# A change to a kernel

A Trainium2 kernel in raw Bass. Each change is traced through the code before it is run; then its result is given, and at the end why.

## The inputs

From the reference program:

~~~python
kernel_name = 'mk_hybrid_d1_jaxref_r8_73b810'
~~~

The reference program's inputs, by name, type and shape:

~~~text
L0_attn_a_x: float32 [8, 512, 128]
L0_attn_a_in_proj_w: float32 [4, 384, 128]
L0_attn_a_in_proj_b: float32 [4, 384]
L0_attn_a_out_proj_w: float32 [4, 128, 128]
L0_attn_a_out_proj_b: float32 [4, 128]
L0_attn_a_ffn1_w: float32 [4, 512, 128]
L0_attn_a_ffn1_b: float32 [4, 512]
L0_attn_a_ffn2_w: float32 [4, 128, 512]
L0_attn_a_ffn2_b: float32 [4, 128]
L0_attn_a_ln1_w: float32 [4, 128]
L0_attn_a_ln1_b: float32 [4, 128]
L0_attn_a_ln2_w: float32 [4, 128]
L0_attn_a_ln2_b: float32 [4, 128]
L0_attn_a_final_w: float32 [128]
L0_attn_a_final_b: float32 [128]
L0_attn_b_W_q: float32 [128, 128]
L0_attn_b_W_k: float32 [128, 128]
L0_attn_b_W_v: float32 [128, 128]
L0_attn_b_W_o: float32 [128, 128]
L0_ffn_centroids: float32 [8, 128]
L0_ffn_Wp: float32 [128, 128]
L0_ffn_bp: float32 [128]
L0_ffn_W1: float32 [8, 128, 512]
L0_ffn_b1: float32 [8, 512]
L0_ffn_W2: float32 [8, 512, 128]
L0_ffn_b2: float32 [8, 128]
~~~

## The kernel

This version passes the check below. Parts that the changes do not touch are left out, as marked.

~~~python
import math
from contextlib import ExitStack
import numpy as np
import concourse.bass as bass
from concourse import mybir
F32 = mybir.dt.float32
BF16 = mybir.dt.bfloat16
ALU = mybir.AluOpType
ACT = mybir.ActivationFunctionType
AX = mybir.AxisListType
P = 128
D = 128
T = 512
TT = T // P
JOBS = 8
H, HD = 16, 8
LAYERS = 4
FT = 4
E = 8
EPS = 1e-5
NEG = -3.0e38
SHIFT = 24.0
N_CONST = 21
ONES_PAIR = float(np.array([0x3F803F80], np.uint32).view(np.float32)[0])
NPART = 3
ROW_ALIBI = NPART * NPART * HD
N_ALIBI = 12
ROW_MAX = 96
ROWS = ROW_MAX + NPART
LOADS = 2 * NPART
PAIRS = H // 2
QUADS = H // 4
CPP = 5
CHUNKS = PAIRS * CPP
CPQ = 2 * CPP
HCOLS = 1536
PCOLS = 1280
SKEW = 2 * CPP
AP_QKV, AP_BV, AP_COL, AP_N = 0, 384, 512, 516
FP_W1, FP_W2, FP_B2, FP_WO, FP_BO, FP_COL, FP_N = 0, 512, 1024, 1152, 1280, 1408, 1414
BP_N = 6 * D
MP_C, MP_WP, MP_BP, MP_B1, MP_N = 0, 8, 136, 137, 137 + 32
STREAMS = (6, 2)
GROUPS = len(STREAMS)
TILE = 256
CAPS = tuple(n * T for n in STREAMS)
GTILES = tuple((2 * n + E * (TILE - 1)) // TILE for n in CAPS)
GROWS = tuple(E * n + (k - 2 * n // TILE) * TILE for n, k in zip(CAPS, GTILES))
GBASE = (0, GROWS[0])
ETILES = sum(GTILES)
WN = 2 * FT * P + FT + D
# ... lines 52 to 58 stand in the diff
    eng.get_value_cache().nocache = True
def hybrid_kernel(nc, x, apack, fpack, final, bpack, mpack, b2e, w1e, w2e,
                  alibi, rope, out, part_scr):
    ctx = ExitStack()
    with ctx:
        def sb(name, shape, dt=F32):
            return ctx.enter_context(nc.sbuf_tensor(name, shape, dt))
        def sem(name):
            return ctx.enter_context(nc.semaphore(name))
        xs = sb("xs", [P, JOBS * TT, D])
        ident = sb("ident", [P, P])
        ident_b = sb("ident_b", [P, P], BF16)
        mask_a = sb("mask_a", [P, P], BF16)
        mask_b = sb("mask_b", [P, P], BF16)
        half = sb("half", [P, TT])
        mhalf = sb("mhalf", [P, TT])
        ones = sb("ones", [P, 1])
        ap_sb = sb("ap_sb", [P, AP_N])
        fp_sb = sb("fp_sb", [P, FP_N])
        fin_sb = sb("fin_sb", [P, 2 * D])
        bp_sb = sb("bp_sb", [P, BP_N])
        mp_sb = sb("mp_sb", [P, MP_B1])
        bqs = sb("bqs", [P, 1])
        stats = sb("stats", [P, TT, 6])
        mv = sb("mv", [P, TT, 2])
        veps = sb("veps", [P, TT])
        rstd = sb("rstd", [P, TT])
        xn = sb("xn", [P, TT, D])
        xnT = sb("xnT", [P, T])
        xnT2 = sb("xnT2", [P, T])
        qk = sb("qk", [P, 2, T])
        resid = sb("resid", [P, 2, T])
        rtmp = sb("rtmp", [P, 2, T])
        parts = sb("parts", [P, 2, NPART, T], BF16)
        QS = [sb(f"QS{i}", [P, H, T], BF16) for i in range(2)]
        KS = [sb(f"KS{i}", [P, H, T], BF16) for i in range(2)]
        V = [sb(f"V{i}", [P, TT, H, HD + 1]) for i in range(4)]
        big = sb("big", [P, 12288])
        Pq = [big[:, n * 4 * HCOLS:(n + 1) * 4 * HCOLS].rearrange("p (h c) -> p h c", h=4) for n in range(2)]
        WX = WN + 2 * D
        pack = [big[:, WX * n:WX * n + WN] for n in range(DEEP)]
        W1 = [pack[n][:, 0:FT * P] for n in range(DEEP)]
        W2 = [pack[n][:, FT * P:2 * FT * P].rearrange("p (f d) -> p f d", f=FT) for n in range(DEEP)]
        B1 = [pack[n][:, 2 * FT * P:2 * FT * P + FT] for n in range(DEEP)]
        B2 = [pack[n][:, WN - D:WN] for n in range(DEEP)]
        xrows = [big[:, WX * n + WN:WX * (n + 1)].rearrange("p (h d) -> p h d", h=2) for n in range(DEEP)]
        rest = big[:, WX * DEEP:]
        yrows = [rest[:, 2 * D * n:2 * D * (n + 1)].rearrange("p (h d) -> p h d", h=2) for n in range(3)]
        xcols = [rest[:, 768 + TILE * n:768 + TILE * (n + 1)] for n in range(2)]
        hT = [rest[:, 1280 + FT * TILE * n:1280 + FT * TILE * (n + 1)].rearrange("p (f t) -> p f t", f=FT) for n in range(2)]
        fhT = sb("fhT", [P, FT, T])
        ones_square = fhT[:, 0, 0:P]
        rope_sb = fhT
        mx = sb("mx", [P, H, 10])
        mneg = sb("mneg", [P, TT, H])
        mres = sb("mres", [P, TT, H])
        mparts = sb("mparts", [P, TT, P], BF16)
        mT = sb("mT", [NPART * H, T], BF16)
        spare = sb("spare", [P, 4])
        OT = sb("OT", [P, QUADS, T])
        rl = sb("rl", [P, H])
        attn = sb("attn", [P, TT, D])
        attnT = sb("attnT", [P, T])
# ... lines 122 to 139 left out
        before = sb("before", [P, E + 1, E])
# ... lines 141 to 253 left out
        pick_step = sem("pick_step")
        sum_step = sem("sum_step")
        weight_step = sem("weight_step")
        route_step = sem("route_step")
        route_pow = sem("route_pow")
        stored = sem("stored")
        block = ctx.enter_context(nc.Block())
        class Chain:
            def __init__(self, eng, s, n, each, k=0):
                self.eng, self.s, self.base, self.each, self.k = eng, s, n * each, each, k
            def link(self, ins, wait=True):
                ins.then_inc(self.s, 1)
                self.k += 1
                assert self.k <= self.each
                if wait:
                    self.eng.wait_ge(self.s, self.base + self.k)
            def end(self):
                assert self.k == self.each, (self.k, self.each)
        def tiles(buf, J):
            if isinstance(J, int):
                return buf[:, J * TT:(J + 1) * TT, :]
            return buf[:, bass.ds(J * TT, TT), :]
        def tile1(buf, J, t):
            if isinstance(J, int):
                return buf[:, J * TT + t, :]
            return buf[:, bass.ds(J * TT + t, 1), :].rearrange("p a d -> p (a d)")
        A_CHUNKS = [[(0, 0, 3)], [(0, 0, 2), (0, 384, 0)], [(1, 0, 3)], [(1, 0, 2), (1, 384, 0)],
                    [(0, 0, 1), (1, 256, 1)]]
        B_CHUNKS = [[(0, 0, 0)], [(0, 0, 1), (0, 384, 3)], [(1, 0, 0)], [(1, 0, 1), (1, 384, 3)],
                    [(0, 0, 2), (1, 256, 2)]]
        KT_COL = [0, 512, 1024, 896]
        def position(b, i, pos, jobs, job_a, job_b, extras):
            ja, ca = divmod((i + 1) * CHUNKS + pos + SKEW, CHUNKS)
            for what, rel, at in extras:
                if at == (pos, 0) and 0 <= i + rel < jobs:
                    what(b, i + rel)
            if 0 <= ja < jobs and job_a:
                job_a(b, ja, ca)
            if 0 <= i < jobs and job_b:
                job_b(b, i, pos)
            for what, rel, at in extras:
                if at == (pos, 1) and 0 <= i + rel < jobs:
                    what(b, i + rel)
        def order(encoder, rope, tile, finish):
            for n in range(-2 * CHUNKS, ENC * CHUNKS):
                encoder(n // CHUNKS, n % CHUNKS)
            tiles_order(0, lambda n: encoder(ENC + n // CHUNKS, n % CHUNKS), tile, finish,
                        lambda n: rope(-2 + n // CHUNKS, n % CHUNKS))
            for n in range(-2 * CHUNKS + 2 * GTILES[1] - HEAD_LAG, JOBS * CHUNKS):
                rope(n // CHUNKS, n % CHUNKS)
            tiles_order(1, lambda n: rope(JOBS + n // CHUNKS, n % CHUNKS), tile, finish, None)
        def tiles_order(round_, tail, tile, finish, head):
            p = 0
            for h in range(2 * ETILES):
                while p < min(2 * CHUNKS, TAIL_LEAD + TAIL_RATE * h):
                    tail(p)
                    p += 1
                tile(round_, h // 2, h % 2)
                q = h - 2 * GTILES[0]
                if q >= 0:
                    finish(round_, q)
                    if head and q >= HEAD_LAG:
                        head(q - HEAD_LAG)
# ... lines 317 to 323 stand in the diff
            if isinstance(b, int):
                if b == ENC:
                    return LN_B + j
                if j < 4:
                    return [1, 3, 6, 9][j]
            return b + j + JOBS
        LN_B = JOBS + ENC
        XT_B = ENC
        def slot_loads(round_, k):
            return round_ * len(range(k, ETILES, DEEP))
        def first_of_group(S):
            return S % JOBS in (0, STREAMS[0])
        def last_of_group(S):
            return S % JOBS in (STREAMS[0] - 1, JOBS - 1)
        def group(S):
            return GROUPS * (S // JOBS) + (S % JOBS >= STREAMS[0])
        ROUTE = ENC - JOBS
        COMBINE_FROM, COMBINE_EVERY = (HEAD_LAG - 2, 7), 6
        COMBINE = {4: (-2, 25), 5: (-2, 35), 6: (-1, 10), 7: (-1, 20)}
        COMBINE_BESIDE = 4
        @block.tensor
        def _(pe):
            mm = nc.tensor.matmul
            def transposes(rows_ready, n, made):
                pe.wait_ge(rows_ready, n + 1)
                for t in range(TT):
                    last = nc.tensor.transpose(bankF[:, t * P:(t + 1) * P], xn[:, t, :], ident[:])
                last.then_inc(made, 1)
            def route_transposes(S):
                pe.wait_ge(rxn_ready, S + 1)
                if S < JOBS:
                    i = ROUTE + S + 2
                    pe.wait_ge(v_ready, min(i + 3, ENC))
                    pe.wait_ge(mT_ready, min(i + 1, ENC))
                    pe.wait_ge(gelu_done, FT * (i - 1))
                for t in range(TT):
                    last = nc.tensor.transpose(bankT[S // JOBS][:, t * P:(t + 1) * P], xnR[:, S % 2, t, :], ident[:])
                last.then_inc(rxt_made, 1)
            def route_project(S):
                pe.wait_ge(rxnT_ready, S + 1)
                mm(bankT[S // JOBS][:], mp_sb[:, MP_WP:MP_WP + D], xnT2[:], start=True, stop=True).then_inc(xp_ready, 1)
            def route_dots(S):
                pe.wait_ge(cproj_ready, 1)
                pe.wait_ge(xpT_ready, 2 * (S + 1))
                bk, sq = bankT[S // JOBS], sqT[S // JOBS]
                for t in range(TT):
                    mm(bk[:, t * 16:t * 16 + E], xpT[:, t * P:(t + 1) * P], cproj[:], start=True, stop=True)
                    last = mm(bk[:, t * 16 + E:t * 16 + E + 1], sq[:, t * P:(t + 1) * P], ones[:, 0:1],
                              start=True, stop=True)
                last.then_inc(r_ready, 1)
            def route_ranks(S):
                pe.wait_ge(sel_ready, S + 1)
                if S < JOBS:
                    i = ROUTE + S + 2
                    if i <= ENC:
                        pe.wait_ge(gelu_done, FT * i)
                    else:
                        pe.wait_ge(f_added, 2 * ENC - 1)
                first = first_of_group(S)
                ranks = bankR[:, 0:TT * E].rearrange("p (t e) -> p t e", t=TT)
                mm(ranks, lower_b[:], sel_b[:], start=True, stop=False)
                for d in range(1, TT):
                    last = mm(ranks[:, d:TT, :], ones_b[:], sel_b[:, 0:TT - d, :], start=False,
# ... lines 387 to 393 left out
            def attention(base, jobs, rope_job):
# ... lines 395 to 426 left out
                def pass_a(b, j, c):
                    pair, k = divmod(c, CPP)
                    if c % CPQ == 0:
                        pe.wait_ge(stack_loaded[pair // 2], LOADS * 16 * (b + j + 1))
# ... lines 431 to 438 left out
                    for n, (h, col, t) in enumerate(A_CHUNKS[k]):
                        hh, w = 2 * pair + h, (t + 1) * P
# ... lines 441 to 444 left out
                def pass_b(b, j, c):
                    pair, k = divmod(c, CPP)
# ... lines 447 to 451 left out
                    for n, (h, col, t) in enumerate(B_CHUNKS[k]):
                        hh, w = 2 * pair + h, T - t * P
                        last = mm(bk[:, col:col + w], K[0:ROWS, hh, t * P:(t + 1) * P], Q[0:ROWS, hh, t * P:T],
                           start=(n == 0 or b + j < CLEARED), stop=(b + j < CLEARED))
                    if b + j >= CLEARED:
# ... lines 457 to 461 left out
                def pv(b, j, g, tiles_of_keys):
                    if tiles_of_keys[0] == 0:
                        if b + j < CLEARED:
                            pe.wait_ge(future_cleared, 4 * (QUADS * (b + j) + g + 1))
                        else:
                            pe.wait_ge(exp_done, CHUNKS * (b + j) + CPQ * (g + 1))
                        if g == 0:
                            pe.wait_ge(v_ready, b + j + 1)
                        if j > 0 or g > 0:
                            pe.wait_ge(ot_done, QUADS * (b + j) + g)
                    for kt in tiles_of_keys:
                        for h in range(4):
                            last = mm(bankPV[32 * h:32 * h + HD + 1, kt * P:T], V[j % 4][:, kt, 4 * g + h, :],
                                      Pq[g % 2][:, h, KT_COL[kt]:KT_COL[kt] + T - kt * P],
                                      start=(kt == 0), stop=(kt == TT - 1))
                    if kt == TT - 1:
                        last.then_inc(pv_done, 1)
# ... lines 479 to 489 left out
                    for g in range(QUADS):
                        last = nc.tensor.transpose(bankR[:, g * P:(g + 1) * P], OT[:, g, t * P:(t + 1) * P], ident[:])
                    last.then_inc(otT_ready, 1)
                def attn_transposes(b, j):
                    pe.wait_ge(norm_done, TT * (b + j + 1))
                    for t in range(TT):
                        last = nc.tensor.transpose(bankR[:, t * P:(t + 1) * P], attn[:, t, :], ident[:])
                    last.then_inc(attnT_made, 1)
                def out_project(b, j):
                    pe.wait_ge(attnT_ready, b + j + 1)
                    if not rope_job and j % 4 == 0:
                        pe.wait_ge(fpack_loaded, 4 * (b + j) + 16)
                    wo = bp_sb[:, 5 * D:6 * D] if rope_job else fp_sb[:, FP_WO:FP_WO + D]
                    for t in range(TT):
                        last = mm(bankR[:, t * D:(t + 1) * D], attnT[:, t * P:(t + 1) * P], wo, start=True, stop=True)
                    last.then_inc(o_ready, 1)
                def max_transposes(b, j):
                    pe.wait_ge(mparts_ready, b + j + 1)
                    if j >= 2 and not rope_job:
                        pe.wait_ge(gelu_done, FT * (b + j - 1))
                    else:
                        pe.wait_ge(v_ready, b + min(j + 1, jobs - 1) + 1)
                    for t in range(TT):
                        last = nc.tensor.transpose(mT_ps[:, t * P:(t + 1) * P],
                                                   mparts[:, t, :], ident_b[:])
                    last.then_inc(mT_made, 1)
                def ffn_xt(b, j):
                    if j > ROUTE:
                        pe.wait_ge(route_step, 18 * (j - ROUTE - 1) + 1)
                    transposes(fxn_ready, b + j, fxt_ready)
                def ffn_up(b, j, ft):
                    if ft == 0:
                        pe.wait_ge(fxnT_ready, b + j + 1)
                    if ft >= 2:
                        pe.wait_ge(gelu_done, FT * (b + j) + ft - 1)
                    mm(bankG[ft][:], fp_sb[:, FP_W1 + ft * P:FP_W1 + (ft + 1) * P], xnT[:],
                       start=True, stop=True).then_inc(h_ready, 1)
                def ffn_down(b, j, t):
                    if t == 0:
                        pe.wait_ge(gelu_done, FT * (b + j + 1))
                        if j > ROUTE:
                            pe.wait_ge(slot_step, 3 * (j - ROUTE - 1) + 1)
                            if last_of_group(j - ROUTE - 1):
                                pe.wait_ge(table_step, 12 * group(j - ROUTE - 1) + 1)
                    for ft in range(FT):
                        last = mm(bankR[:, t * D:(t + 1) * D], fhT[:, ft, t * P:(t + 1) * P],
                                  fp_sb[:, FP_W2 + ft * D:FP_W2 + (ft + 1) * D],
                                  start=(ft == 0), stop=(ft == FT - 1))
                    if t == TT - 1:
                        last.then_inc(y_ready, 1)
                extras = [(xt, 2, (0, 1))]
                if rope_job:
                    extras += [(lambda b, j, k=k: project_rope(b, j, k), 2, (3 + 2 * k, 1)) for k in range(4)]
                    extras += [(project_v, 2, (12, 1))]
                else:
                    extras += [(lambda b, j, k=k: project(b, j, k), 2, (4 + 3 * k, 1)) for k in range(2)]
                    extras += [(project_v, 2, (10, 1))]
                if not rope_job:
                    extras += [(lambda b, j, ft=ft: ffn_up(b, j, ft), -1, ((26, 1), (27, 1), (30, 0), (30, 0))[ft])
                               for ft in range(FT)]
                second = ((22, 1), (23, 1), (25, 1)) if rope_job else ((30, 0),) * 3
                third = ((32, 1), (33, 1), (34, 1)) if rope_job else ((33, 1), (34, 1), (35, 1))
                for g, rel, at in ((0, 0, ((14, 1), (18, 1), (19, 1))), (1, 0, second), (2, 0, third)):
                    for n, kts in enumerate(((0,), (1,), (2, 3))):
                        extras += [(lambda b, j, g=g, kts=kts: pv(b, j, g, kts), rel, at[n])]
                for n, kts in enumerate(((0,), (1,), (2, 3))):
                    extras += [(lambda b, j, kts=kts: pv(b, j, 3, kts) if b + j < CLEARED else None, -1, (2 + n, 1)),
                               (lambda b, j, kts=kts: pv(b, j, 3, kts) if b + j >= CLEARED else None, -1, (1 + n, 1))]
                extras += [(lambda b, j, t=t: ot_transposes(b, j, t), -1, (7 + 2 * t, 1)) for t in range(TT)]
                extras += [(attn_transposes, -1, (15, 1)), (out_project, -1, (17, 1)), (max_transposes, 1, (31 if rope_job else 34, 1))]
                if not rope_job:
                    extras += [(ffn_xt, -1, (24, 1))]
                    extras += [(lambda b, j, t=t: ffn_down(b, j, t), -1, (35 + t, 1)) for t in range(TT)]
                if rope_job:
                    route = ((route_transposes, -1, 22), (route_project, -1, 23), (route_dots, -1, 25), (route_ranks, -2, 3))
                    extras += [(lambda b, j, what=what: what(JOBS + j), rel, (pos, 1)) for what, rel, pos in route]
                else:
                    route = ((route_transposes, 17), (route_project, 19), (route_dots, 22), (route_ranks, 33))
                    extras += [(lambda b, j, what=what: what(j - ROUTE) if j >= ROUTE else None, -2, (pos, 1))
                               for what, pos in route]
                return lambda i, pos: position(base, i, pos, jobs, pass_a, pass_b, extras)
            def rows_to_columns(round_, i):
                n = round_ * ETILES + i
                pe.wait_ge(w_loaded[i % DEEP], 2 * 16 * (slot_loads(round_, i % DEEP) + i // DEEP + 1))
                if i == 0:
                    jobs = ENC + round_ * JOBS
                    pe.wait_ge(a_used, CHUNKS * jobs)
                    pe.wait_ge(exp_done, CHUNKS * jobs)
                if n >= 1:
                    pe.wait_ge(exT_ready, n)
                for h in range(2):
                    last = nc.tensor.transpose(bankX[:, h * P:(h + 1) * P], xrows[i % DEEP][:, h, :], ident[:])
                last.then_inc(ex_ready, 1)
            def up(round_, i):
                n = round_ * ETILES + i
                pe.wait_ge(exT_ready, n + 1)
                for ft in range(FT):
                    if n >= 1 and ft % 2 == 0:
                        pe.wait_ge(egelu_done, FT * (n - 1) + ft + 2)
                    mm(bankH[ft // 2][:, (ft % 2) * TILE:(ft % 2 + 1) * TILE], W1[i % DEEP][:, ft * P:(ft + 1) * P],
                       xcols[n % 2], start=True, stop=True).then_inc(eh_ready, 1)
            def down(round_, i):
                n = round_ * ETILES + i
                pe.wait_ge(egelu_done, FT * (n + 1))
                if n >= 2:
                    pe.wait_ge(ey_added, n - 1)
                for h in range(2):
                    for ft in range(FT):
                        last = mm(bankY[n % 2][:, h * D:(h + 1) * D], hT[n % 2][:, ft, h * P:(h + 1) * P],
                                  W2[i % DEEP][:, ft, :], start=(ft == 0), stop=(ft == FT - 1))
                last.then_inc(ey_ready, 1)
            def tile(round_, i, half_tile):
                if half_tile == 0:
                    if i == 0:
                        rows_to_columns(round_, 0)
                    up(round_, i)
                    if i + 1 < ETILES:
                        rows_to_columns(round_, i + 1)
                else:
                    if i >= 1:
                        down(round_, i - 1)
                    if i == ETILES - 1:
                        down(round_, i)
            pe.wait_ge(const_done, N_CONST)
            pe.wait_ge(pv_clear, 1)
            pe.wait_ge(load_const, 16 * 3)
            pe.wait_ge(c_step, 1)
            mm(bankR[:, 0:E], ones_square, cn[:, 0, :], start=True, stop=True).then_inc(c_made, 1)
            order(attention(0, ENC, False), attention(ENC, JOBS, True), tile, lambda round_, q: None)
        @block.scalar
        def _(act):
            A = nc.scalar.activation
            def route_columns(S):
                act.wait_ge(rxt_made, S + 1)
                A(xnT2[:], bankT[S // JOBS][:], ACT.Copy).then_inc(rxnT_ready, 1)
            def route_squares(S):
                act.wait_ge(xp_ready, S + 1)
                bk = bankT[S // JOBS]
                A(xpT, bk[:], ACT.Identity, bias=mp_sb[:, MP_BP:MP_BP + 1]).then_inc(xpT_ready, 1)
                A(sqT[S // JOBS], bk[:], ACT.Square, bias=mp_sb[:, MP_BP:MP_BP + 1]).then_inc(xpT_ready, 1)
            def attention(base, jobs, rope_job):
                def xnt(b, j):
                    act.wait_ge(xt_ready, (XT_B + j if rope_job else b + j) + 1)
                    if not rope_job and j % 4 == 0:
                        act.wait_ge(apack_loaded, 4 * (b + j) + 16)
                    if rope_job:
                        A(xnT[:], bankF[:], ACT.Copy).then_inc(xnT_ready, 1)
                    else:
                        A(xnT[:], bankF[:], ACT.Identity, bias=ap_sb[:, AP_COL + 1:AP_COL + 2],
                          scale=ap_sb[:, AP_COL:AP_COL + 1]).then_inc(xnT_ready, 1)
                def evac_qk(b, j, k):
                    if k == 0 and j % 4 == 0:
                        A(bqs[:], ap_sb[:, AP_COL + 2:AP_COL + 3], ACT.Copy, scale=1.0 / math.sqrt(HD)).then_inc(bqs_ready, 4)
                        act.wait_ge(bqs_ready, b + j + 4)
                    act.wait_ge(proj_ready, 3 * (b + j) + k + 1)
                    if k == 0 and j >= 1:
                        act.wait_ge(p3_ready, 2 * (b + j))
                    if k == 0:
                        A(qk[:, 0, :], bankF[:], ACT.Identity, bias=bqs[:], scale=1.0 / math.sqrt(HD)).then_inc(qk_ready, 1)
                    else:
                        A(qk[:, 1, :], bankF[:], ACT.Identity,
                          bias=ap_sb[:, AP_COL + 3:AP_COL + 4]).then_inc(qk_ready, 1)
                def exps(b, j, c):
                    pair, k = divmod(c, CPP)
                    g = pair // 2
                    if c % CPQ == 0 and (j > 0 or g >= 2):
                        act.wait_ge(pv_done, QUADS * (b + j) + g - 1)
                    if c == 0 and j == 0 and rope_job:
                        for n in range(3):
                            act.wait_ge(y_stored[n], 16 * len(range(n, ETILES, 3)))
                    act.wait_ge(b_ready, CHUNKS * (b + j) + c + 1)
                    bk = bankB[c % 2]
                    h0 = 2 * (pair % 2)
                    if k < 4:
                        dst = Pq[g % 2][:, h0 + k // 2, (k % 2) * T:(k % 2) * T + T]
                        src = bk[:]
                    else:
                        dst = Pq[g % 2][:, h0:h0 + 2, 2 * T:PCOLS]
                        src = bk[:].rearrange("p (h c) -> p h c", h=2)
                    A(dst, src, ACT.Exp).then_inc(exp_done, 1)
                def evac_ot(b, j, g):
                    act.wait_ge(pv_done, QUADS * (b + j) + g + 1)
                    if g == 0 and j > 0:
                        act.wait_ge(otT_ready, TT * (b + j))
                    A(OT[:, g, :], bankPV[:], ACT.Copy).then_inc(ot_done, 1)
                def evac_attn(b, j):
                    act.wait_ge(attnT_made, b + j + 1)
                    A(attnT[:], bankR[:], ACT.Copy).then_inc(attnT_ready, 1)
                extras = [(xnt, 2, (1, 1))]
                if not rope_job:
                    extras += [(lambda b, j, k=k: evac_qk(b, j, k), 2, (5 + 3 * k, 0)) for k in range(2)]
                extras += [(lambda b, j: evac_ot(b, j, 3) if b + j >= CLEARED else None, -1, (4, 1)),
                           (lambda b, j: evac_ot(b, j, 3) if b + j < CLEARED else None, -1, (5, 1))]
                extras += [(lambda b, j, g=g, at=at: evac_ot(b, j, g), 0, (at, 1)) for g, at in enumerate((20, 26 if rope_job else 30, 35 if rope_job else 36))]
                extras += [(evac_attn, -1, (15, 1))]
                def ffn_x(b, j):
                    act.wait_ge(fxt_ready, b + j + 1)
                    A(xnT[:], bankF[:], ACT.Identity, bias=fp_sb[:, FP_COL + 1:FP_COL + 2],
                      scale=fp_sb[:, FP_COL:FP_COL + 1]).then_inc(fxnT_ready, 1)
                def ffn_gelu(b, j):
                    if j >= 1:
                        act.wait_ge(y_ready, b + j)
                    for ft in range(FT):
                        act.wait_ge(h_ready, FT * (b + j) + ft + 1)
                        A(fhT[:, ft, :], bankG[ft][:], ACT.Gelu,
                          bias=fp_sb[:, FP_COL + 2 + ft:FP_COL + 3 + ft]).then_inc(gelu_done, 1)
                if not rope_job:
                    extras += [(ffn_x, -1, (25, 1)), (ffn_gelu, -1, (27, 1))]
                if rope_job:
                    route = ((route_columns, 22), (route_squares, 24))
                    extras += [(lambda b, j, what=what: what(JOBS + j), -1, (pos, 1)) for what, pos in route]
                else:
                    route = ((route_columns, 18), (route_squares, 20))
                    extras += [(lambda b, j, what=what: what(j - ROUTE) if j >= ROUTE else None, -2, (pos, 1))
                               for what, pos in route]
                return lambda i, pos: position(base, i, pos, jobs, None, exps, extras)
            act.wait_ge(const_done, N_CONST)
            act.wait_ge(load_const, 16 * 3)
            def columns(round_, i):
                n = round_ * ETILES + i
                if i == 0:
                    act.wait_ge(pv_done, QUADS * (ENC + round_ * JOBS))
                act.wait_ge(ex_ready, n + 1)
                A(xcols[n % 2], bankX[:, 0:TILE], ACT.Copy).then_inc(exT_ready, 1)
            def tile(round_, i, half_tile):
                n = round_ * ETILES + i
                if half_tile:
                    if i + 1 < ETILES:
                        columns(round_, i + 1)
                    return
                if i == 0:
                    columns(round_, 0)
                if n >= 2:
                    act.wait_ge(ey_ready, n - 1)
                for ft in range(FT):
                    if ft % 2 == 0:
                        act.wait_ge(eh_ready, FT * n + ft + 2)
                    A(hT[n % 2][:, ft, :], bankH[ft // 2][:, (ft % 2) * TILE:(ft % 2 + 1) * TILE], ACT.Gelu,
                      bias=B1[i % DEEP][:, ft:ft + 1]).then_inc(egelu_done, 1)
            order(attention(0, ENC, False), attention(ENC, JOBS, True), tile, lambda round_, q: None)
        @block.vector
        def _(dve):
            v = nc.vector
            def ln_stats(n, J, steps=ln_step):
                ch = Chain(dve, steps, n, 3)
                for t in range(TT):
                    last = v.bn_stats(stats[:, t, :], tile1(xs, J, t))
                ch.link(last)
                v.tensor_copy(spare[:, 0:1], half[:, 0:1])
                for t in range(TT):
                    last = v.bn_aggr(mv[:, t, :], stats[:, t, :])
                ch.link(last)
                ch.link(v.tensor_scalar(veps[:], mv[:, :, 1], EPS, None, ALU.add), wait=False)
                ch.end()
            def ln_apply(n, J, power=rstd_ready, done=xn_ready, in_place=False):
                dve.wait_ge(power, n + 1)
                for t in range(TT):
                    row = tile1(xs, J, t)
# ... lines 748 to 899 left out
            def route_layernorm(S):
# ... lines 901 to 904 left out
                else:
                    dve.wait_ge(x_added, 2 * (ENC + M + 1))
# ... lines 907 to 925 left out
            def rope_ln():
                dve.wait_ge(combined, 1)
                ln_stats(ln_index(ENC, 0), 0)
                dve.wait_ge(xt_ready, XT_B)
                dve.wait_ge(fxt_ready, ENC)
                ln_apply(ln_index(ENC, 0), 0)
# ... lines 932 to 938 left out
            def attention(base, jobs, rope_job):
# ... lines 940 to 983 left out
                def take_v(b, j):
                    dve.wait_ge(proj_ready, (3 * ENC + j + 1) if rope_job else 3 * (b + j) + 3)
# ... lines 986 to 995 left out
                def maxima(b, j, c):
                    pair, k = divmod(c, CPP)
                    dve.wait_ge(a_ready, CHUNKS * (b + j) + c + 1)
                    bk = bankA[c % 3]
                    if k < 4:
                        h = 2 * pair + k // 2
                        dst = mx[:, h, 4 * (k % 2):4 * (k % 2) + 4]
                        src = bk[:].rearrange("p (n c) -> p n c", n=4)
                    else:
                        dst = mx[:, 2 * pair:2 * pair + 2, 8:10]
                        src = bk[:].rearrange("p (h n c) -> p h n c", h=2, n=2)
                    v.tensor_reduce(dst, src, axis=AX.X, op=ALU.max).then_inc(a_used, 1)
                def negate_split(b, j):
# ... lines 1009 to 1015 left out
                    if b + j < CLEARED:
# ... lines 1017 to 1142 left out
            order(attention(0, ENC, False), attention(ENC, JOBS, True), tile, finish)
        @block.gpsimd
        def _(pool):
# ... lines 1146 to 1199 left out
                fb = fin_sb[:, D:2 * D].unsqueeze(1).broadcast_to([P, TT, D])
                g.tensor_tensor(xload, xload, fb, ALU.add).then_inc(xr_biased, 1)
            def final_rows(M):
                rows = xs[:, M * TT:(M + 1) * TT, :]
                fw = fin_sb[:, 0:D].unsqueeze(1).broadcast_to([P, TT, D])
                pool.wait_ge(rfin_step, 3 * M + 1)
                g.tensor_tensor(rows, rows, fw, ALU.mult).then_inc(rfin_step, 1)
                pool.wait_ge(rfin_step, 3 * M + 2)
                pool.wait_ge(xr_biased, M + 1)
                g.tensor_tensor(rows, rows, xload, ALU.add).then_inc(rfin_step, 1)
            def route_rsqrt(n):
                pool.wait_ge(rln_step, 3 * n + 3)
                g.tensor_tensor(rrstd[:], rveps[:], mhalf[:], ALU.pow).then_inc(rrstd_ready, 1)
            def norm_root(S):
                pool.wait_ge(route_step, 18 * S + 2)
                g.tensor_tensor(s4[:, 1, :], s4[:, 0, :], half[:], ALU.pow).then_inc(route_pow, 1)
            def picked_root(S):
                pool.wait_ge(pick_step, 15 * S + 15)
                g.tensor_tensor(picks[:, 2:4, :], picks[:, 2:4, :],
                                half[:].unsqueeze(1).broadcast_to([P, 2, TT]), ALU.pow).then_inc(route_pow, 1)
            def scatter(S, places):
                if S == 0 and places[0] == 0:
                    pool.wait_ge(x_cleared, 16 * 2 * CLEARS)
                if places[0] == 0:
                    pool.wait_ge(slots_ready, S + 1)
                for c in places:
                    g.indirect_dma_start(
                        out=x_rows, out_offset=bass.IndirectOffsetOnAxis(ap=slots[:, S % JOBS, c:c + 1], axis=0),
                        in_=xnR[:, S % 2, c % TT, :], in_offset=None).then_inc(x_scattered[S % 2], 16)
            def gather(S):
                m = S % JOBS
                if first_of_group(S):
                    for n in range(3):
                        done = S // JOBS * ETILES + (GTILES[0] if m == 0 else ETILES)
                        pool.wait_ge(y_stored[n], 16 * len(range(n, done, 3)))
                if S >= 2:
                    pool.wait_ge(combined, S - 1)
                if S % 2 == 1:
                    pool.wait_ge(x_scattered[0], 16 * TT * JOBS * (S // JOBS + 1))
                    pool.wait_ge(x_scattered[1], 16 * TT * JOBS * (S // JOBS + 1))
                elif S < 2:
                    pool.wait_ge(y_ready, ENC)
                for c in range(2 * TT):
                    g.indirect_dma_start(
                        out=yg[S % 2][:, c, :], out_offset=None, in_=y_rows,
                        in_offset=bass.IndirectOffsetOnAxis(ap=slots[:, m, c:c + 1], axis=0)).then_inc(y_gathered[S % 2], 16)
            def attention(base, jobs, rope_job):
                def split(b, j, k):
                    n = 2 * (b + j) + k
                    pool.wait_ge(p1_ready, n + 1)
                    g.tensor_tensor(resid[:, k, :], qk[:, k, :], parts[:, k, 0, :], ALU.subtract).then_inc(r1_ready, 1)
                def split3(b, j, k):
                    n = 2 * (b + j) + k
                    pool.wait_ge(p2_ready, n + 1)
                    g.tensor_tensor(parts[:, k, 2, :], resid[:, k, :], parts[:, k, 1, :],
                                    ALU.subtract).then_inc(p3_ready, 1)
                def clear_future(b, j, pair):
                    pool.wait_ge(exp_done, CHUNKS * (b + j) + CPP * (pair + 1))
                    h0 = 2 * (pair % 2)
                    rows = Pq[(pair // 2) % 2][:, h0:h0 + 2, :]
                    for n, blocks in ((6, rows.rearrange("p h (n c) -> p (h n) c", c=T)[:, :, 0:P]),
                                      (2, rows[:, :, KT_COL[3]:KT_COL[3] + P])):
                        g.affine_select(out=blocks, in_=blocks, compare_op=ALU.is_ge, fill=0.0, base=0,
# ... lines 1263 to 1271 stand in the diff
                def second_stack(b, j):
                    if isinstance(b, int) and b + j == 0:
                        pool.wait_ge(p3_ready, 2)
                        init_stack(1)
                def clear_alibi(b, j):
                    if j == 0:
                        pool.wait_ge(x_added, 2 * ENC)
                        for i in range(2):
                            g.dma_start(QS[i][ROW_ALIBI:ROW_ALIBI + N_ALIBI, :, :], alibi[2]).then_inc(alibi_cleared, 16)
                if not rope_job:
                    extras += [(second_stack, 2, (14, 1))]
                    extras += [(lambda b, j: rsqrt(b + j, fln_step, frstd_ready), -1, (20, 1))]
                    extras += [(lambda b, j, n=n: first_ln(b, j, n), 2, (17 + 8 * n, 1)) for n in range(2)]
                    route = ((lambda S: route_rsqrt(2 * S), -2, 1), (final_bias, -1, 33), (final_rows, -2, 4),
                             (lambda S: route_rsqrt(2 * S + 1), -2, 8), (norm_root, -2, 24), (picked_root, -2, 32))
                    for k in range(TT):
                        route += ((lambda S, k=k: scatter(S, (2 * k, 2 * k + 1)) if S >= STREAMS[0] - 1 else None, -2, 35 + k),)
                    for c, at in enumerate(SPREAD):
                        route += ((lambda S, c=c: scatter(S, (c,)) if S < STREAMS[0] - 1 else None, -3, at),)
                    extras += [(lambda b, j, what=what: what(j - ROUTE) if j >= ROUTE else None, rel, (pos, 1))
                               for what, rel, pos in route]
                else:
                    route = ((lambda S: route_rsqrt(JOBS + S), -1, 20), (norm_root, -1, 26), (picked_root, -1, 37)) + tuple(
                        (lambda S, c=c: scatter(S, (c,)), -2, at) for c, at in enumerate(SPREAD))
                    extras += [(lambda b, j, what=what: what(JOBS + j), rel, (pos, 1))
                               for what, rel, pos in route]
                    extras += [(clear_alibi, 2, (0, 1))]
                    extras += [(lambda b, j, S=S, i=i: gather(S) if j == i + 2 else None, 2, (pos - 8, 1))
                               for S, (i, pos) in COMBINE.items()]
                return lambda i, pos: position(base, i, pos, jobs, None, None, extras)
            def tile(round_, i, half_tile):
                pass
            def finish(round_, q):
                S, at = divmod(q - COMBINE_FROM[round_], COMBINE_EVERY)
                if at == 0 and -1 <= S < COMBINE_BESIDE - 1:
                    gather(round_ * JOBS + S + 1)
                if round_ == 0 and q == HEAD_LAG - 1:
                    rsqrt(ln_index(ENC, 0))
                if round_ == 1 and q == 2 * GTILES[1]:
                    for S in range(JOBS + COMBINE_BESIDE, 2 * JOBS):
                        gather(S)
            rsqrt(ln_index(0, 0))
            pool.wait_ge(c_step, 2)
            g.tensor_tensor(cn[:, 1, :], cn[:, 2, :], half[:, 0:1].broadcast_to([P, E]),
                            ALU.pow).then_inc(cproj_pow, 1)
            pool.wait_ge(rstd_ready, 2)
            pool.wait_ge(cproj_pow, 1)
            init_stack(0)
            order(attention(0, ENC, False), attention(ENC, JOBS, True), tile, finish)
        @block.sync
        def _(sp):
            xv = x.rearrange("b (t p) d -> p (b t) d", p=P)
            ov = out.rearrange("b (t p) d -> p (b t) d", p=P)
            sp.dma_start(xs[:, 0:TT, :], xv[:, 0:TT, :]).then_inc(x_loaded[0], 16)
            for dst, src in ((ap_sb, apack[0]), (fp_sb, fpack[0])):
                sp.dma_start(dst[:], src).then_inc(apack_loaded if dst is ap_sb else fpack_loaded, 16)
            for dst, src in ((fin_sb, final), (bp_sb, bpack), (mp_sb, mpack[:, 0:MP_B1])):
                sp.dma_start(dst[:], src).then_inc(load_const, 16)
            sp.dma_start(xs[:, TT:, :], xv[:, TT:, :]).then_inc(x_loaded[1], 16)
            def attention(base, jobs, rope_job):
                def layer(b, j):
                    return (b + j) // JOBS if isinstance(b, int) else ((b + j) >> 3) & (LAYERS - 1)
# ... lines 1334 to 1400 left out
            def load_tile(round_, i):
# ... lines 1402 to 1411 left out
                elif i in (0, 4):
                    sp.wait_ge(pv_done, QUADS * (ENC + round_ * JOBS) - (1 if i == 0 else 0))
# ... lines 1414 to 1435 left out
            def finish(round_, q):
                if round_ == 0 and q == 0:
                    sp.wait_ge(y_ready, ENC)
                    sp.dma_start(rope_sb[:], rope).then_inc(rope_loaded, 16)
            order(attention(0, ENC, False), attention(ENC, JOBS, True), tile, finish)
# ... lines 1441 to 1505 left out
~~~

## The check

Each version is built for the chip and then run in the instruction-level simulator with its race detector on. The run must end, and the outputs must be finite and agree with the reference within bounds. A version can fail by a data race, a semaphore race, a deadlock, NaN or inf, wrong values, a read of memory that it has not written, or a refusal by the build. The simulator fills memory that was never written with NaN and refuses most reads of bytes that still belong to an earlier tile. The race detector takes semaphore waits and drains, with what follows from them, as order. Queue order serves between TensorE's matmuls and transposes, except in the row-tile case below; on another engine it does not order a compute instruction's write after an earlier compute instruction's read, whatever the distance. It also counts as data races, when nothing orders them, two engines on one PSUM bank and 32-partition quadrant, reads included; two matmuls from different row tiles of one tiling mode into one bank and quadrant; and two Pool instructions in which different Q7 cores both read or both write the same 16 partitions, the cores being counted from each operand's start partition. A wait on an engine's compute instruction covers its earlier compute instructions. Most reads of SBUF or PSUM bytes last written under another tensor's name are refused, padding included.

## Change 1, to the kernel above

~~~diff
--- before.py
+++ after.py
@@ -52,7 +52,7 @@
 DEEP = 6
 CLEAR = N_ALIBI * H * T // D
 CLEARS = -(-sum(GROWS) // CLEAR)
-TAIL_LEAD, TAIL_RATE = 4, 1.5
+TAIL_LEAD, TAIL_RATE = 5, 1.5
 SPREAD = (6, 9, 11, 14, 16, 18, 22, 25)
 HEAD_LAG = 13
 def _plain(eng):
@@ -317,7 +317,7 @@
             finish(round_, 2 * GTILES[1])
         ROPE_EACH = 4
         ENC = LAYERS * JOBS
-        CLEARED = ENC - JOBS + 2
+        CLEARED = ENC + JOBS
         def ln_init(j):
             return [0, 2, 4, 5, 7, 8, 10, 11][j]
         def ln_index(b, j):
@@ -1263,9 +1263,8 @@
                                         pattern=[[0, n], [1, P]],
                                         channel_multiplier=-1).then_inc(future_cleared, 1)
                 extras = []
-                if not rope_job:
-                    extras += [(lambda b, j, pair=pair: clear_future(b, j, pair) if j < CLEARED else None, 0,
-                                (CPP * (pair + 1) - 1, 1)) for pair in range(PAIRS)]
+                extras += [(lambda b, j, pair=pair: clear_future(b, j, pair), 0,
+                            (CPP * (pair + 1) - 1, 1)) for pair in range(PAIRS)]
                 extras += [(lambda b, j: split(b, j, 0), 2, (5, 1)), (lambda b, j: split(b, j, 1), 2, (8, 1)),
                           (lambda b, j: split3(b, j, 0), 2, (10, 1)), (lambda b, j: split3(b, j, 1), 2, (13, 1)),
                           (lambda b, j: rsqrt(ln_index(b, j)), 3, (34, 1))]
~~~

### Trace

1. The hunks.
 - `TAIL_LEAD` goes 4 to 5: the interleave of tail positions and expert tiles, on every engine.
 - `CLEARED` goes from 26 to ENC + JOBS = 40: the branches in `pass_b`, `pv`, `negate_split`, the placing of group 3's `pv` and `evac_ot`; `future_cleared`, `Pq`, bankB, bankPV.
 - `clear_future` is registered for all encoder and rope jobs: Pool `affine_select` on `Pq`, semaphore `future_cleared`.

2. Semaphore counts. Each pair increments `future_cleared` twice, so 16 per job. `pv` waits `4 * (QUADS * (b + j) + g + 1)`. Job 0, g 0: 4, which is pairs 0 and 1. Job 26: 416 from earlier jobs, g 0 needs 420. Rope base 32, j 0: 512 before, g 0 needs 516. Last: job 39, g 3 needs 640 = 40 × 16. No job is skipped, since b + j ≤ 39 < 40. The counts close.

3. Does the clear zero the right blocks? The first `affine_select` takes columns 0, 512 and 1024, each 128 wide, in two heads (6 blocks); the second takes 896 to 1023. `KT_COL` is 0, 512, 1024, 896, and each key tile's diagonal block is its first 128 columns. Predicate column − partition ≥ 0 keeps query ≥ key. Writes are disjoint, SBUF only, from partition 0 for all operands, so each Q7 core keeps its own partitions. Closed.

4. Is `Pq` ordered around the new writes? The clear waits `exp_done` at `CHUNKS * (b + j) + CPP * (pair + 1)`; for rope job 32, pair 0: 1285, its five exps. The next exps on that half wait `pv_done`, and that `pv` waited for the clears. Rope's first exps also wait `y_stored`. Expert weight loads into `big`: i = 0 waits `pv_done` 127, so group 2 of job 31 is done, and packs 0 to 3 end at column 5648, inside Pq[0]. Pack 4 crosses 6144 and waits 128. `columns` waits the full count before `xcols`. Ordered through PE's wait.

5. PSUM. In `pass_b`, every matmul becomes start and stop, with no mask matmul. For chunk 1, columns 0:384 and 384:512 share a bank; the Trainium skill's PSUM page says `first_mm` clears bits and not data, so the first result survives the second start. Nothing accumulates afterwards. Closed for printed lines; 457 to 461 are left out, and 457 to 460 are the branch no longer taken.

6. Why the lead matters: group 3 of job 31 was at positions 1, 2, 3 of the tail and is now at 2, 3, 4. At h = 0 the tail runs p < 4 before and p < 5 now. ACT's first `columns` waits `pv_done` 128 before it can fill `xcols`, and PE's `up(0)` waits `exT_ready`. With lead 4, PE would block in `up` ahead of position 4's `pv`. With lead 5, p = 0..4 includes it. The same holds for rope's tail (160). Closed by `TAIL_LEAD, TAIL_RATE = 5, 1.5`.

7. `evac_ot` 3 moves to p = 5, after ACT's tile h = 0. Formerly it was at p = 4, also after that tile. PE's `ot_transposes` come at p = 7. ACT's tile half 0 needs group 3's `pv` (`pv_done` 128) and bankX and bankH work, all of which PE issues at h = 0. No cycle. Later tail counts are all one larger, reaching 80 by h = 50, ahead of group 1's tiles at h = 62.

8. Can Pool now stall PE in a cycle, as routing work shares its queue from position i = 26? Encoder: g 1 at 30 needs the clear at 19; g 2 at 33 needs 29; g 3 next job needs 39. Before 29 Pool meets `norm_root` (24), fed by PE `route_dots` (22). The clear at 29 waits ACT's exp 29, behind `ffn_gelu` (27), which needs `ffn_up` at (30, 0); those precede `pv` g 1 in the list, and PE's `pv` needs only the clear at 19. `picked_root` (32) and the scatters of `S >= STREAMS[0] - 1` (35 on) follow 29 and precede 39; their feeders include `route_ranks` (33), ahead of g 3. Rope: g 1 at 22 needs 19, g 2 at 32 needs 29 (past `norm_root` 26, fed from 25), g 3 needs 39 (past `picked_root` 37). Scatter at 6 waits `slots_ready`, after ranks at 3, before g 0 at 14. Rope's gathers lie at i = −2 and −1, before any rope clear. No cycle in printed lines; DVE's routing positions are left out.

9. Values: `negate_split` takes its `b + j < CLEARED` arm for jobs 26 to 39; its body is left out. A select overwrites future entries, even large ones, with 0.0. Whether rope scores suit that arm is not shown.

10. No fault is found. The riskiest access is job 31's group 3 against the first expert tile, closed by the lead of 5. Remaining risk: the unseen `negate_split` arm and DVE positions. The forecast is a pass.

Verdict before the run: it passes the check (chance of passing: 77 in 100).

### Result

The version deadlocked.

~~~text
DeadlockException: Deadlock detected!
simulate(): machine quiescent with 10 timeline(s) still parked — deadlock:
  Core 0: PE waits for ACT, ACT waits for PE.
  Core 0: PE is stuck at I-14207 (EventSemaphore, just before kernel.py:589): exT_ready (Sem172) is 8 and must be >= 9. ACT I-23235 (Activation, kernel.py:713) would add 1, but comes 2 instructions after I-23231, where ACT is stuck; 83 more instructions would add to it.
  Core 0: ACT is stuck at I-23231 (Activation, kernel.py:694): h_ready (Sem159) is 126 and must be >= 127. PE I-14218 (Matmult, kernel.py:525) would add 1, but comes 8 instructions after I-14207, where PE is stuck; 1 more instruction would add to it.
  Core 0: SP is stuck at I-38466 (TensorLoad, kernel.py:1413): ey_added (Sem176) is 7 and must be >= 8. DVE I-31401 (TensorTensor, kernel.py:1100) would add 1, but comes 1 instruction after I-31400, where DVE is stuck; 84 more instructions would add to it.
  Core 0: DVE is stuck at I-31400 (EventSemaphore, just before kernel.py:1100): ey_ready (Sem175) is 7 and must be >= 8. PE I-14230 (Matmult, kernel.py:598) would add 1, but comes 18 instructions after I-14207, where PE is stuck; 84 mor
~~~

## Trying a fix

PE stands in `up(0, 8)`: `exT_ready` is 8 and must be 9, from ACT's `columns(0, 8)`. ACT stands in job 31's `ffn_gelu`: `h_ready` is 126 and must be 127, from `ffn_up` ft 2. SP and DVE wait behind PE, for `ey_added` and `ey_ready`; the message is cut. ACT issues `columns(0, 8)` at h = 15. With `TAIL_LEAD` 5 its tail first runs p < 27.5, so `ffn_gelu` at 27 comes ahead; lead 4 stopped at 26. PE issues ft 2 at position 30, reached at h = 17, behind `up(0, 8)` at h = 16. The changed lead closes the cycle. A repair must admit p = 4 at h = 0, for group 3's `pv`, yet exclude p = 27 at h = 15: 4 < lead <= 4.5. Rope's tail has no `ffn_gelu`.

~~~diff
--- before.py
+++ after.py
@@ -53,5 +53,5 @@
 CLEAR = N_ALIBI * H * T // D
 CLEARS = -(-sum(GROWS) // CLEAR)
-TAIL_LEAD, TAIL_RATE = 5, 1.5
+TAIL_LEAD, TAIL_RATE = 4.5, 1.5
 SPREAD = (6, 9, 11, 14, 16, 18, 22, 25)
 HEAD_LAG = 13
~~~

At h = 0 the bound 4.5 still admits position 4, so `pv_done` can reach 128. At h = 15 the bound is exactly 27, so `columns(0, 8)` precedes `ffn_gelu`; PE then passes h = 16 and 17 and reaches position 30 at h = 18. Odd h keep lead 4's counts, even h those of lead 5. Still unproved are the later tail positions against left-out DVE code, and the rope jobs' cleared arm, which the failed run never reached. A pass is likely. Chance of passing: 80 in 100.

The patched version passed the check.

The run confirms the cure: 4.5 admits position 4 at h = 0 and holds `ffn_gelu` behind `columns(0, 8)`. Nothing of the change is given up except half a position of lead. "A repair must admit p = 4" is too strong: returning group 3 of both job 31 and job 39 to positions 1 to 3 would lift that bound. Nor must p = 27 be excluded at h = 15: a lead just above 6 would put PE's position 30 at h = 16, ahead of `up(0, 8)`, and so break this cycle too, though its other waits were not checked. Speed was not timed, and the patched version was not run on a chip.

## Why change 1 failed

The rule is in the code: each engine follows its program order plus semaphore waits, so a wait must not stand ahead of work that its own producer needs. Lead 4 protected these lines by ending ACT's tail at position 26 for h = 15. By the Trainium skill ACT is strict FIFO and PE keeps matmul order, so a chip would hang too (not run).

The trace in hindsight. Step 7 stopped short: "Later tail counts are all one larger" is true until the tail runs out, but it was followed only by a check that the tail ends before h = 62. It assumed that shifting the tail against the tiles matters only at the start and the end. Step 6 tested h = 0 alone. Its point there is right, because group 3's later positions need a lead above 4, but it says nothing of later h; the patched version shows that 4.5 is enough.

Step 8 came closest. It wrote that ACT's `ffn_gelu` (27) needs `ffn_up` at (30, 0), but compared this only with `pv` and Pool work, so "No cycle in printed lines" can hold at most for cycles through Pool, and is false of the printed lines as a whole. The missing test was which half tiles fall between positions 27 and 30. Evaluating `TAIL_LEAD + TAIL_RATE * h` at h = 15, 16 and 17, beside ACT's `columns(round_, i + 1)` and PE's `exT_ready, n + 1`, shows the cycle from printed code. The step 10 pass therefore rested on one boundary.

To carry over. When a constant shifts one interleaved stream against another on in-order engines, list each place where a consumer is issued at an earlier position than its producer, and compute for both engines which instructions of the other stream fall in that gap, not only at the first trip. List also each wait in one stream for work in the other, as `columns` waits for group 3's `pv`.
